# A change to a kernel

A Trainium2 kernel in raw Bass. Each change is traced through the code before it is run; then its result is given, and at the end why.

## The inputs

The reference program's inputs, by name, type and shape:

~~~text
x: float32 [8, 100, 256]
ctx_2048: float32 [8, 1444, 256]
mask_1xSxS2_ff0: float32 [1, 100, 1444]
g_xattn: float32 [2]
g_ffn: float32 [2]
L0_xattn_Wq: float32 [256, 2048]
L0_xattn_bq: float32 [2048]
L0_xattn_Wk: float32 [256, 512]
L0_xattn_bk: float32 [512]
L0_xattn_Wv: float32 [256, 512]
L0_xattn_bv: float32 [512]
L0_xattn_Wo: float32 [2048, 256]
L0_xattn_qn_w: float32 [128]
L0_xattn_kn_w: float32 [128]
L0_ffn_gate_weight: float32 [8, 256]
L0_ffn_wi: float32 [8, 256, 1024]
L0_ffn_wo: float32 [8, 1024, 256]
L1_xattn_Wq: float32 [256, 256]
L1_xattn_bq: float32 [256]
L1_xattn_Wkv: float32 [256, 512]
L1_xattn_bkv: float32 [512]
L1_xattn_Wp: float32 [256, 256]
L1_xattn_bp: float32 [256]
L1_ffn_Wr: float32 [8, 256]
L1_ffn_Wg: float32 [8, 176, 256]
L1_ffn_Wu: float32 [8, 176, 256]
L1_ffn_Wd: float32 [8, 256, 176]
L1_ffn_Wsg: float32 [352, 256]
L1_ffn_Wsu: float32 [352, 256]
L1_ffn_Wsd: float32 [256, 352]
~~~

## The kernel

This version passes the check below. Parts that the changes do not touch are left out, as marked.

~~~python
from contextlib import ExitStack
import numpy as np
import concourse.bass as bass
from concourse import mybir
F32 = mybir.dt.float32
BF16 = mybir.dt.bfloat16
I16 = mybir.dt.int16
I32 = mybir.dt.int32
ALU = mybir.AluOpType
ACT = mybir.ActivationFunctionType
AX = mybir.AxisListType
P = 128
BANK = 512
B = 8
S = 100
T = B * S
NT = -(-T // P)
TR = T - (NT - 1) * P
SE = 1444
D = 256
DC = D // P
LN_EPS = 1e-5
RMS_EPS = 1e-6
HUGE = 3.0e38
ROUND = 12582912.0
class Space:
# ... lines 27 to 33 left out
    def sb(self, name, shape, dt=F32):
        return self.ctx.enter_context(self.nc.sbuf_tensor(f"{self.stage}_{name}", shape, dt))
    def ps(self, name, shape, dt=F32):
        return self.ctx.enter_context(self.nc.psum_tensor(f"{self.stage}_{name}", shape, dt))
    def sem(self, name):
        self.sems.append(self.nc.alloc_semaphore(f"{self.stage}_{name}"))
        return self.sems[-1]
class Chain:
    def __init__(self, eng, sem, base=0):
        self.eng, self.sem, self.base, self.n = eng, sem, base, 0
    def __call__(self, ins):
        self.n += 1
        ins.then_inc(self.sem, 1)
        self.eng.wait_ge(self.sem, self.base + self.n)
def wait_apart(eng, sem, value, passed):
    eng.wait_ge(sem, value)
    eng.sem_inc(passed, 1)
# ... lines 51 to 60 left out
        sp = Space(nc, ctx, "const")
        zeroed, zeroedb, made = sp.sem("zeroed"), sp.sem("zeroedb"), sp.sem("made")
        block = ctx.enter_context(nc.Block())
        @block.gpsimd
        def _(pool):
            make_identity(pool, ident, zeroed, made)
            make_identity(pool, identb, zeroedb, made)
            pool.memset(ones[:, :], 1.0).then_inc(made, 1)
def layer_norm(nc, stage, ident, x_src, add_src, gate, x_dst, xnT, xrow=None):
    with ExitStack() as ctx:
        sp = Space(nc, ctx, stage)
        x = xrow if xrow is not None else sp.sb("x", [P, NT, D])
        sq = sp.sb("sq", [P, NT, D])
        add = sp.sb("add", [P, NT, D]) if add_src is not None else None
# ... lines 75 to 79 left out
        dve_own, sqrted, normed, turned, evac, stored, var_ready = (
            sp.sem(n) for n in ("dve_own", "sqrted", "normed", "turned", "evac", "stored", "var_ready"))
        block = ctx.enter_context(nc.Block())
# ... lines 83 to 85 left out
        def _(sp_):
# ... lines 87 to 101 left out
        def _(act):
            if add is not None:
                act.wait_ge(loaded, 16 * n_loads)
                act.activation(g[:, 1:2], g[:, 0:1], ACT.Tanh).then_inc(tanhed, 1)
            if xnT is not None:
                act.wait_ge(var_ready, 1)
                act.activation(stat[:, 2, :], stat[:, 1, :], ACT.Sqrt).then_inc(sqrted, 1)
        @block.vector
        def _(dve):
# ... lines 111 to 142 left out
        def _(pe):
            if xnT is None:
                return
            pe.wait_ge(normed, 1)
            for j in range(4):
                c, n0 = j // 2, 4 * (j % 2)
                tiles = range(n0, min(n0 + 4, NT))
                for n in tiles:
                    rows = P if n < NT - 1 else TR
                    at = (n - n0) * P
                    mm = pe.transpose(xt[j][:, at:at + rows], x[0:rows, n, c * P:(c + 1) * P],
                                      ident[0:rows, 0:rows])
                mm.then_inc(turned, 1)
NH, NKV, HD = 16, 4, 128
KC = -(-SE // P)
KR = SE - (KC - 1) * P
SOFT = float(HD) ** -0.5
def attention0(nc, ident, xnT, ctxT, mask, Wq, bq, Wk, bk, Wv, bv, Wo, qn_w, kn_w, out):
# ... lines 161 to 163 left out
    NJ = 8
    NSQ = KC * NKV + NH
    TG = 4
    NG = KC // TG
    rows_of = lambda c: P if c < KC - 1 else KR
    with ExitStack() as ctx:
        sp = Space(nc, ctx, "a0")
        wq = sp.sb("wq", [P, DC, NH * HD])
# ... lines 172 to 174 left out
        bk_all = sp.sb("bk", [P, NKV * HD])
        bv_all = sp.sb("bv", [P, NKV * HD])
        bq_all = sp.sb("bq", [S, NH, HD])
        qn_col = sp.sb("qn", [P, 2])
        kn_col = sp.sb("kn", [P, 1])
        maskt = sp.sb("mask", [S, SE])
        xb = sp.sb("xb", [P, DC, S])
        cx = sp.sb("ctx", [P, DC, SE])
        krow = sp.sb("krow", [P, KC, NKV * HD])
        KT = sp.sb("KT", [P, NKV, SE])
        V = sp.sb("V", [P, KC, NKV * HD])
        QO = sp.sb("QO", [P, NH, S])
        orow = sp.sb("orow", [S, NH, HD])
        prob = sp.sb("prob", [S, 2, SE])
        PT = sp.sb("PT", [P, NG, TG * S])
        kstat = sp.sb("kstat", [P, 4, KC * NKV])
        qstat = sp.sb("qstat", [S, 4, NH])
        soft = sp.sb("soft", [S, 4, NH])
        junk = sp.sb("junk", [P, NJ, HD])
        ores = sp.sb("ores", [S, D])
        psum = sp.ps("banks", [P, 8, BANK])
        flat = psum[:, :, :].rearrange("p b n -> p (b n)")
        bank = [psum[:, i, :] for i in range(8)]
        SB = [bank[0:3], bank[3:6]]
# ... lines 199 to 212 stand in the diff
        def _(sync):
            sync.dma_start(wk[:, :, :], Wk.rearrange("(c p) n -> p c n", p=P)).then_inc(weights, 16)
            sync.dma_start(wv[:, :, :], Wv.rearrange("(c p) n -> p c n", p=P)).then_inc(weights, 16)
            sync.dma_start(bk_all[:, :], bk.to_broadcast([P, NKV * HD])).then_inc(weights, 16)
            sync.dma_start(bv_all[:, :], bv.to_broadcast([P, NKV * HD])).then_inc(weights, 16)
            sync.dma_start(wq[:, :, :], Wq.rearrange("(c p) n -> p c n", p=P)).then_inc(weights, 16)
            sync.dma_start(bq_all[:, :, :].rearrange("p h d -> p (h d)"), bq.to_broadcast([S, NH * HD])).then_inc(weights, 16)
            sync.dma_start(qn_col[:, 0:1], qn_w).then_inc(weights, 16)
            sync.dma_start(kn_col[:, :], kn_w).then_inc(weights, 16)
            sync.dma_start(maskt[:, :], mask).then_inc(weights, 16)
            sync.dma_start(wo[:, :, :], Wo.rearrange("(h p) n -> p h n", p=P)).then_inc(weights, 16)
            def batch(b):
                sync.wait_ge(kv_ready, 2 * KC * b)
                sync.dma_start(cx[:, :, :], ctxT[:, :, bass.ds(b * SE, SE)].rearrange("c p n -> p c n")).then_inc(ctx_in, 16)
                sync.wait_ge(q_ready, 4 * b)
                sync.dma_start(xb[:, :, :], xnT[:, :, bass.ds(b * S, S)]).then_inc(x_in, 16)
            sync.dma_start(cx[:, :, :], ctxT[:, :, 0:SE].rearrange("c p n -> p c n")).then_inc(ctx_in, 16)
            sync.dma_start(xb[:, :, :], xnT[:, :, 0:S]).then_inc(x_in, 16)
            with sync.Fori(0, B - 1) as b:
                batch(b + 1)
                sync.wait_ge(wo_evac, b + 1)
                sync.dma_start(out[b], ores[:, :]).then_inc(stored, 16)
# ... lines 235 to 279 stand in the diff
                    at, w = parts[n]
                    mm = pe.matmul(SB[h % 2][n][0:S, 0:w], QO[:, h, :], KT[:, h // G, at:at + w],
                                   start=True, stop=True)
                    if n == NP - 1:
                        mm.then_inc(s_ready, 1)
                def turn(h, g):
                    if g == 0:
                        pe.wait_ge(exp_done, NH * b + h + 1)
                    pe.wait_ge(pt_evac, NG * NH * b + NG * h + g)
                    for j in range(TG):
                        c = TG * g + j
                        n = rows_of(c)
                        mm = pe.transpose(BPT[0:n, j * S:(j + 1) * S], prob[:, h % 2, c * P:c * P + n],
                                          ident[0:S, 0:S])
                    mm.then_inc(pt_ready, 1)
# ... lines 295 to 322 left out
                for n in range(4):
                    for h in range(4):
                        mm = pe.transpose(bank[n][:, h * S:(h + 1) * S], orow[:, 4 * n + h, :], ident[0:S, 0:S])
                    mm.then_inc(ot_ready, 1)
                pe.wait_ge(ot_evac, 4 * (b + 1))
                for h in range(NH):
                    mm = pe.matmul(bank[4][0:S, 0:D], QO[:, h, :], wo[:, h, :], start=(h == 0), stop=(h == NH - 1))
                mm.then_inc(wo_ready, 1)
        @block.vector
        def _(dve):
            own0 = Chain(dve, own_)
            own0(dve.memset(kstat[:, :, :], 1.0))
            dve.wait_ge(weights, N_WEIGHTS)
# ... lines 336 to 347 stand in the diff
                        if c == 0:
# ... lines 349 to 380 stand in the diff
                        wait_apart(dve, pt_ready, NG * NH * b + NG * (h - 1), passed)
                    dve.tensor_tensor_reduce(prob[:, h % 2, :], score_of[h % 2], maskt[:, :], 1.0, -HUGE,
                                             ALU.add, ALU.max, soft[:, 0, h:h + 1]).then_inc(max_found, 1)
                    dve.wait_ge(max_found, NH * b + h + 1)
                    dve.tensor_scalar(soft[:, 1, h:h + 1], soft[:, 0, h:h + 1], -1.0, None,
                                      ALU.mult).then_inc(max_done, 1)
                maximum(0)
                maximum(1)
                for h in range(NH):
                    dve.wait_ge(pt_ready, NG * NH * b + NG * h + 2)
# ... lines 391 to 394 left out
                    dve.wait_ge(pv_done, NG * NH * b + NG * (h + 1))
                    dve.wait_ge(sum_turned, NH * b + h + 1)
                    dve.tensor_scalar(orow[:, h, :], BO[0:S, 0:HD], soft[:, 3, h:h + 1], None,
                                      ALU.mult).then_inc(o_evac, 1)
                    if h + 2 < NH:
                        maximum(h + 2)
                dve.wait_ge(wo_ready, b + 1)
                dve.wait_ge(stored, 16 * b)
                dve.tensor_copy(ores[:, :], bank[4][0:S, 0:D]).then_inc(wo_evac, 1)
        @block.scalar
# ... lines 405 to 440 stand in the diff
                                   accum_out=soft[:, 2, h:h + 1]).then_inc(exp_done, 1)
                exponential(0)
                for h in range(NH):
                    for g in (0, 2):
                        act.wait_ge(pt_ready, NG * NH * b + NG * h + g + 1)
                        act.wait_ge(pv_done, NG * NH * b + max(NG * (h - 1) + g + 1, 0))
                        if g < NG - 1:
                            act.copy(PT[:, g, :], BPT[:, 0:TG * S]).then_inc(pt_evac, 1)
                            if h + 1 < NH:
                                exponential(h + 1)
# ... lines 451 to 460 left out
def route(sp, own, pe_logits, exped, logits, gate, small, top, E, index_weight):
# ... lines 462 to 464 left out
    wide = [P, NT, E]
# ... lines 466 to 484 left out
def moe0(nc, ident, ones, xnT, xrow, gateT, wi, wo, out):
    HC = I0 // P
    W4 = 4 * CAP
    with ExitStack() as ctx:
        sp = Space(nc, ctx, "m0")
        gw = sp.sb("gw", [P, DC, E0])
        before = sp.sb("before", [P, P])
# ... lines 492 to 504 left out
        psum = sp.ps("banks", [P, 8, BANK])
        bank = [psum[:, i, :] for i in range(8)]
# ... lines 507 to 512 left out
        passed = sp.sem("passed")
        block = ctx.enter_context(nc.Block())
# ... lines 515 to 517 left out
        def _(pool):
            pool.memset(before[:, :], 1.0).then_inc(pool_own, 1)
            pool.iota(slot_no[:, :], [[1, CAP]], 0, 0, allow_small_or_imprecise_dtypes=True).then_inc(set_up, 1)
            pool.iota(index_weight[:, :, :], [[0, NT], [-1, E0]], E0, 0,
                      allow_small_or_imprecise_dtypes=True).then_inc(set_up, 1)
            pool.memset(gate[:, 0], 0.0).then_inc(set_up, 1)
            pool.wait_ge(pool_own, 1)
            pool.affine_select(out=before[:, :], in_=before[:, :], compare_op=ALU.is_gt, fill=0.0, base=0,
                               pattern=[[1, P]], channel_multiplier=-1).then_inc(set_up, 1)
        @block.sync
        def _(sync):
# ... lines 529 to 543 left out
        def _(dve):
# ... lines 545 to 566 left out
            for j in range(4):
                k, half = j // 2, j % 2
# ... lines 569 to 588 left out
        def _(act):
            act.wait_ge(to_exp, 1)
            act.activation(gate[:, 2], gate[:, 2], ACT.Exp).then_inc(exp_done, 1)
            with act.Fori(0, E0 // 2) as i:
                for j in range(2):
                    if j == 0:
                        act.wait_ge(e_ready, 2 * i)
                    for half in range(2):
                        act.wait_ge(h_ready, 4 * i + 2 * j + half + 1)
                        act.activation(hid[:, j, 4 * half:4 * half + 4, :].rearrange("p c s -> p (c s)"),
                                       bank[half + 2 * j][:, 0:W4], ACT.Gelu).then_inc(gelu_done, 1)
# ... lines 600 to 666 left out
def moe1(nc, ident, xnT, WrT, Wgu, Wd, out):
    FN = F1 // FC1
    with ExitStack() as ctx:
        sp = Space(nc, ctx, "m1")
# ... lines 671 to 681 left out
        psum = sp.ps("banks", [P, 8, BANK])
        bank = [psum[:, i, :] for i in range(8)]
# ... lines 684 to 687 left out
        passed = sp.sem("passed")
        logits = bank[0][:, 0:NT * E1].rearrange("p (n e) -> p n e", n=NT)
        NQ = FN * 2
        block = ctx.enter_context(nc.Block())
        @block.gpsimd
        def _(pool):
            pool.iota(index_weight[:, :, :], [[0, NT], [-1, E1]], E1, 0,
                      allow_small_or_imprecise_dtypes=True).then_inc(set_up, 1)
            pool.memset(gate[:, 0], 0.0).then_inc(set_up, 1)
            pool.memset(weight[:, :, E1:NX1], 1.0).then_inc(set_up, 1)
            pool.memset(acc[:, :, :], 0.0).then_inc(set_up, 1)
        @block.sync
        def _(sync):
# ... lines 701 to 713 left out
        def _(act):
# ... lines 715 to 727 left out
        def _(dve):
# ... lines 729 to 735 left out
            with dve.Fori(0, NX1 // 2) as i:
# ... lines 737 to 739 left out
                for j in range(2):
                    for q in range(NQ):
                        c, half = q // 2, q % 2
# ... lines 743 to 760 left out
        def _(pe):
# ... lines 762 to 769 left out
            with pe.Fori(0, NX1 // 2) as i:
                for j in range(2):
                    pe.wait_ge(w_in, 64 * i + 32 * (j + 1))
                    for q in range(NQ):
                        c, half = q // 2, q % 2
# ... lines 775 to 791 left out
H1, HD1 = 16, 16
F16 = mybir.dt.float16
NR = 4
RK = B * SE // NR
CH = -(-RK // P)
CR = RK - (CH - 1) * P
NM = -(-RK // BANK)
LW = RK - (NM - 1) * BANK
LCH = -(-LW // P)
LN255 = float(np.log(255.0))
QT1 = T // P
NMAIN = H1 * QT1
# ... lines 804 to 810 stand in the diff
        w = sp.sb("w", [P, DC, 2 * C])
        bias = sp.sb("bias", [P, 2 * C])
# ... lines 813 to 835 stand in the diff
        width = [BANK] * (NM - 1) + [LW]
        @block.sync
        def _(sync):
            sync.dma_start(w[:, :, :], Wkv.rearrange("(c p) n -> p c n", p=P)).then_inc(w_in, 16)
            sync.dma_start(bias[:, :], bkv.to_broadcast([P, 2 * C])).then_inc(w_in, 16)
            with sync.Fori(0, NR) as r:
                for m in range(NM):
                    sync.wait_ge(cx_used, NM * r + m + 1)
                    at = m * BANK
                    sync.dma_start(cx[:, :, at:at + width[m]],
# ... lines 846 to 852 stand in the diff
                            "a r q n -> (a r) q n")
                        sync.dma_start(dst, kT[32 * i:32 * i + 32, m % 2, :, 0:width[m]]).then_inc(stored_k[m % 2], 16)
# ... lines 855 to 864 stand in the diff
        def _(pool):
            pool.tensor_copy(id16[:, :], ident[:, :]).then_inc(id_done, 1)
# ... lines 867 to 908 stand in the diff
            mm.then_inc(vt_ready, 1)
            pe.wait_ge(vd_done, 1)
            for k in range(DC):
                mm = pe.matmul(xps[:, 1, k * P:(k + 1) * P], ones[:, :], vdiag[:, k, :], start=True, stop=True)
# ... lines 913 to 960 stand in the diff
            own(dve.tensor_reduce(vcol[:, :, 0], xps[:, 0, 0:C].rearrange("p (k n) -> p k n", k=DC), AX.X, ALU.max))
            own(dve.tensor_scalar(vcol[:, :, 1], vcol[:, :, 0], 1.0 / 127.0, 1e-8, ALU.mult, ALU.max))
            dve.nop().then_inc(sv_done, 1)
            own(dve.reciprocal(vcol[:, :, 2], vcol[:, :, 1]))
            for k in range(DC):
                i = dve.tensor_scalar(vdiag[:, k, :], ident[:, :], vcol[:, k, 2:3], None, ALU.mult)
                own(i)
# ... lines 968 to 984 stand in the diff
    with ExitStack() as ctx:
        sp = Space(nc, ctx, "q1")
        w = sp.sb("w", [P, DC, C])
        bias = sp.sb("bias", [P, C])
        q = sp.sb("q", [P, NT, C])
        st = sp.sb("st", [P, 4, NT, H1])
        nsq_t = sp.sb("nsq_t", [P, H1, QT1])
        qrep = sp.sb("qrep", [P, NT, H1, 8, HD1], F16)
        qT = sp.sb("qT", [P, 2, T], F16)
        id16 = sp.sb("id16", [P, P], F16)
        psum = sp.ps("qp", [P, 4, BANK])
        tps = [sp.ps(f"tp{i}", [P, T], F16) for i in range(2)]
        names = ("w_in", "q_ready", "q_evac", "own", "rep", "turned", "t_evac", "stored", "id_done", "nsq")
        (w_in, q_ready, q_evac, own_, rep, turned, t_evac, stored, id_done, nsq) = (
            sp.sem(n) for n in names)
        stored_q = [sp.sem(f"stored_q{i}") for i in range(2)]
        block = ctx.enter_context(nc.Block())
        rows_of = lambda n: P if n < NT - 1 else TR
        @block.sync
        def _(sync):
            sync.dma_start(w[:, :, :], Wq.rearrange("(c p) n -> p c n", p=P)).then_inc(w_in, 16)
            sync.dma_start(bias[:, :], bq.to_broadcast([P, C])).then_inc(w_in, 16)
            sync.wait_ge(nsq, 1)
            sync.dma_start(nsq_dram, nsq_t[:, :, :].rearrange("p h n -> p (h n)")).then_inc(stored, 16)
            sync.dma_start(nsql_dram, st[0:TR, 3, NT - 1, :]).then_inc(stored, 16)
            for h in range(H1):
                sync.wait_ge(t_evac, h + 1)
                sync.dma_start(q_dram[h], qT[:, h % 2, :]).then_inc(stored_q[h % 2], 16)
            sync.wait_ge(stored, 32)
            for i in range(2):
                sync.wait_ge(stored_q[i], 16 * H1 // 2)
        @block.gpsimd
        def _(pool):
            pool.tensor_copy(id16[:, :], ident[:, :]).then_inc(id_done, 1)
            pool.memset(q[:, NT - 1, :], 0.0).then_inc(id_done, 1)
        @block.tensor
        def _(pe):
# ... lines 1022 to 1039 left out
        def _(act):
            for h in range(H1):
                act.wait_ge(turned, h + 1)
                if h >= 2:
                    act.wait_ge(stored_q[h % 2], 16 * (h // 2))
                act.copy(qT[:, h % 2, :], tps[h % 2][:, :]).then_inc(t_evac, 1)
        @block.vector
        def _(dve):
# ... lines 1048 to 1070 left out
def attention1(nc, ident, q_dram, nsq_dram, nsql_dram, k_dram, v_dram, sv_dram, Wp, bp, out):
    C = H1 * HD1
# ... lines 1073 to 1079 left out
    with ExitStack() as ctx:
        sp = Space(nc, ctx, "a1")
        kb = sp.sb("kb", [P, 2, RK], F16)
# ... lines 1083 to 1103 left out
        psum = sp.ps("banks", [P, 8, BANK])
# ... lines 1105 to 1111 left out
        passed, q_cleared = sp.sem("passed"), sp.sem("q_cleared")
# ... lines 1113 to 1115 left out
        block = ctx.enter_context(nc.Block())
# ... lines 1117 to 1397 left out
    xa, xb, xc = (dram(f"x_{n}", (T, D)) for n in "abc")
# ... lines 1399 to 1402 left out
    v_dram = dram("v_int", (H1, P, NR * CH, HD1), BF16)
    sv_dram = dram("v_scale", (H1 * HD1, 1))
    with ExitStack() as ctx:
        sp = Space(nc, ctx, "all")
        ident, ones, xnT = sp.sb("ident", [P, P]), sp.sb("ones", [P, P]), sp.sb("xnT", [P, DC, T])
# ... lines 1408 to 1454 left out
~~~

## The check

Each version is built for the chip and then run in the instruction-level simulator with its race detector on. The run must end, and the outputs must be finite and agree with the reference within bounds. A version can fail by a data race, a semaphore race, a deadlock, NaN or inf, wrong values, a read of memory that it has not written, or a refusal by the build. The simulator fills memory that was never written with NaN and refuses most reads of bytes that still belong to an earlier tile.

## Change 1, to the kernel above

~~~diff
--- before.py
+++ after.py
@@ -199,14 +199,19 @@
         score_of = [flat[0:S, 0:SE], flat[0:S, 3 * BANK:3 * BANK + SE]]
         BPT, BO = bank[6], bank[7]
         names = ("weights", "ctx_in", "x_in", "kv_ready", "kv_evac", "squared", "k_var",
-                 "k_sd", "k_rs", "k_norm", "kt_ready", "kt_evac", "q_ready", "q_evac", "q_var", "q_sd",
-                 "q_rs", "q_norm", "qt_ready", "qt_evac", "s_ready", "max_found", "max_done", "sum_turned", "exp_done", "pt_ready", "pt_evac",
+                 "k_sd", "k_rs", "k_norm", "turned", "turned_evac", "q_ready", "q_evac", "q_var", "q_sd",
+                 "q_rs", "q_norm", "s_ready", "max_found", "max_done", "sum_turned", "exp_done", "pt_ready", "pt_evac",
                  "pv_done", "o_evac", "ot_ready", "ot_evac", "wo_ready", "wo_evac", "stored", "set_up", "own")
-        (weights, ctx_in, x_in, kv_ready, kv_evac, squared, k_var, k_sd, k_rs, k_norm, kt_ready,
-         kt_evac, q_ready, q_evac, q_var, q_sd, q_rs, q_norm, qt_ready, qt_evac, s_ready, max_found, max_done, sum_turned,
+        (weights, ctx_in, x_in, kv_ready, kv_evac, squared, k_var, k_sd, k_rs, k_norm, turned,
+         turned_evac, q_ready, q_evac, q_var, q_sd, q_rs, q_norm, s_ready, max_found, max_done, sum_turned,
          exp_done, pt_ready, pt_evac, pv_done, o_evac, ot_ready, ot_evac, wo_ready, wo_evac, stored, set_up,
          own_) = (sp.sem(n) for n in names)
         passed = sp.sem("passed")
+        after = [[(False, c - 2)] if c >= 2 else [] for c in range(KC + 2)]
+        for n in range(4):
+            after[3 + n // 2].append((True, n))
+        units = [u for step in after for u in step]
+        NUNIT = len(units)
         N_WEIGHTS = 16 * 10
         block = ctx.enter_context(nc.Block())
         @block.sync
@@ -235,45 +240,62 @@
             sync.wait_ge(wo_evac, B)
             sync.dma_start(out[B - 1], ores[:, :]).then_inc(stored, 16)
             sync.wait_ge(stored, 16 * B)
+        @block.gpsimd
+        def _(pool):
+            with pool.Fori(0, B) as b:
+                for c in range(KC):
+                    n = rows_of(c)
+                    wait_apart(pool, k_rs, KC * b + c + 1, passed)
+                    for g in range(NKV):
+                        i = pool.tensor_scalar(krow[0:n, c, g * HD:(g + 1) * HD], krow[0:n, c, g * HD:(g + 1) * HD],
+                                               kstat[0:n, 3, c * NKV + g:c * NKV + g + 1], 0.0, ALU.mult, ALU.add)
+                    i.then_inc(k_norm, 1)
         @block.tensor
         def _(pe):
             pe.wait_ge(weights, N_WEIGHTS)
             with pe.Fori(0, B) as b:
+                pe.wait_ge(x_in, 16 * (b + 1))
+                for n in range(4):
+                    for k in range(DC):
+                        mm = pe.matmul(bank[n][0:S, :], xb[:, k, :], wq[:, k, n * BANK:(n + 1) * BANK],
+                                       start=(k == 0), stop=(k == DC - 1))
+                    mm.then_inc(q_ready, 1)
                 pe.wait_ge(ctx_in, 16 * (b + 1))
-                for c in range(KC):
+                def project(c):
                     n = rows_of(c)
                     for j, w in enumerate((wk, wv)):
                         if c < 3:
                             pe.wait_ge(wo_evac, b)
+                            pe.wait_ge(q_evac, 4 * b + (1 if c + j == 0 else 4))
                         else:
                             pe.wait_ge(kv_evac, 2 * KC * b + 2 * (c - 3) + j + 1)
                         for k in range(DC):
                             mm = pe.matmul(SB[j][c % 3][0:n, :], cx[:, k, c * P:c * P + n], w[:, k, :],
                                            start=(k == 0), stop=(k == DC - 1))
                         mm.then_inc(kv_ready, 1)
-                pe.wait_ge(x_in, 16 * (b + 1))
-                pe.wait_ge(kv_evac, 2 * KC * (b + 1))
-                for n in range(4):
-                    for k in range(DC):
-                        mm = pe.matmul(bank[n][0:S, :], xb[:, k, :], wq[:, k, n * BANK:(n + 1) * BANK],
-                                       start=(k == 0), stop=(k == DC - 1))
-                    mm.then_inc(q_ready, 1)
-                for c in range(KC):
-                    n = rows_of(c)
-                    wait_apart(pe, k_norm, KC * b + c + 1, passed)
-                    if c >= 2:
-                        wait_apart(pe, kt_evac, KC * b + c - 1, passed)
-                    for g in range(NKV):
-                        mm = pe.transpose(bank[4 + c % 2][:, g * P:g * P + n], krow[0:n, c, g * HD:(g + 1) * HD],
-                                          ident[0:n, 0:n])
-                    mm.then_inc(kt_ready, 1)
-                pe.wait_ge(q_norm, b + 1)
-                for n in range(4):
-                    for h in range(4):
-                        mm = pe.transpose(bank[n][:, h * S:(h + 1) * S], orow[:, 4 * n + h, :], ident[0:S, 0:S])
-                    mm.then_inc(qt_ready, 1)
-                pe.wait_ge(qt_evac, 4 * (b + 1))
-                pe.wait_ge(kt_evac, KC * (b + 1))
+                def transpose(unit):
+                    queries, m = unit
+                    i = units.index(unit)
+                    if i >= 2:
+                        wait_apart(pe, turned_evac, NUNIT * b + i - 1, passed)
+                    to = bank[6 + i % 2]
+                    if queries:
+                        pe.wait_ge(q_norm, b + 1)
+                        for h in range(4):
+                            mm = pe.transpose(to[:, h * S:(h + 1) * S], orow[:, 4 * m + h, :], ident[0:S, 0:S])
+                    else:
+                        n = rows_of(m)
+                        wait_apart(pe, k_norm, KC * b + m + 1, passed)
+                        for g in range(NKV):
+                            mm = pe.transpose(to[:, g * P:g * P + n], krow[0:n, m, g * HD:(g + 1) * HD],
+                                              ident[0:n, 0:n])
+                    mm.then_inc(turned, 1)
+                for c in range(len(after)):
+                    if c < KC:
+                        project(c)
+                    for unit in after[c]:
+                        transpose(unit)
+                pe.wait_ge(turned_evac, NUNIT * (b + 1))
                 def scores(h, n):
                     if n == 0 and h >= 2:
                         pe.wait_ge(max_done, NH * b + h - 1)
@@ -336,12 +358,18 @@
             own0(dve.tensor_scalar(qn_col[:, 1:2], qn_col[:, 0:1], SOFT, None, ALU.mult))
             dve.nop().then_inc(set_up, 1)
             with dve.Fori(0, B) as b:
-                if True:
-                    for c in range(KC):
+                dve.wait_ge(ot_ready, 4 * b)
+                for n in range(4):
+                    dve.wait_ge(q_ready, 4 * b + n + 1)
+                    dve.tensor_tensor(orow[:, 4 * n:4 * n + 4, :],
+                                      bank[n][0:S, :].rearrange("p (h d) -> p h d", h=4),
+                                      bq_all[:, 4 * n:4 * n + 4, :], ALU.add).then_inc(q_evac, 1)
+                for c in range(KC + 2):
+                    if c < KC:
                         n = rows_of(c)
                         dve.wait_ge(kv_ready, 2 * KC * b + 2 * c + 1)
                         if c == 0:
-                            dve.wait_ge(kt_ready, KC * b)
+                            dve.wait_ge(turned, NUNIT * b)
                         dve.tensor_tensor(krow[0:n, c, :], SB[0][c % 3][0:n, :], bk_all[0:n, :],
                                           ALU.add).then_inc(kv_evac, 1)
                         dve.wait_ge(kv_ready, 2 * KC * b + 2 * c + 2)
@@ -349,32 +377,26 @@
                             dve.wait_ge(pv_done, NG * NH * b)
                         dve.tensor_tensor(V[0:n, c, :], SB[1][c % 3][0:n, :], bv_all[0:n, :],
                                           ALU.add).then_inc(kv_evac, 1)
-                dve.wait_ge(squared, NSQ * b + KC * NKV)
-                dve.tensor_scalar(kstat[:, 1, :], kstat[:, 0, :], 1.0 / HD, RMS_EPS, ALU.mult,
-                                  ALU.add).then_inc(k_var, 1)
-                dve.wait_ge(ot_ready, 4 * b)
-                for n in range(4):
-                    dve.wait_ge(q_ready, 4 * b + n + 1)
-                    dve.tensor_tensor(orow[:, 4 * n:4 * n + 4, :],
-                                      bank[n][0:S, :].rearrange("p (h d) -> p h d", h=4),
-                                      bq_all[:, 4 * n:4 * n + 4, :], ALU.add).then_inc(q_evac, 1)
-                dve.wait_ge(k_sd, b + 1)
-                dve.reciprocal(kstat[:, 3, :], kstat[:, 2, :]).then_inc(k_rs, 1)
-                dve.wait_ge(k_rs, b + 1)
-                for c in range(KC):
-                    n = rows_of(c)
-                    for g in range(NKV):
-                        i = dve.tensor_scalar(krow[0:n, c, g * HD:(g + 1) * HD], krow[0:n, c, g * HD:(g + 1) * HD],
-                                              kstat[0:n, 3, c * NKV + g:c * NKV + g + 1], None, ALU.mult)
-                    i.then_inc(k_norm, 1)
-                dve.wait_ge(squared, NSQ * (b + 1))
-                dve.tensor_scalar(qstat[:, 1, :], qstat[:, 0, :], 1.0 / HD, RMS_EPS, ALU.mult,
-                                  ALU.add).then_inc(q_var, 1)
-                dve.wait_ge(q_sd, b + 1)
-                dve.reciprocal(qstat[:, 3, :], qstat[:, 2, :]).then_inc(q_rs, 1)
-                dve.wait_ge(q_rs, b + 1)
-                dve.tensor_tensor(orow[:, :, :], orow[:, :, :], qstat[:, 3, :].unsqueeze(2).to_broadcast([S, NH, HD]),
-                                  ALU.mult).then_inc(q_norm, 1)
+                    if c >= 2:
+                        at = (slice(0, rows_of(c - 2)), slice((c - 2) * NKV, (c - 1) * NKV))
+                        dve.wait_ge(k_sd, KC * b + c - 1)
+                        dve.reciprocal(kstat[at[0], 3, at[1]], kstat[at[0], 2, at[1]]).then_inc(k_rs, 1)
+                    if 1 <= c <= KC:
+                        at = (slice(0, rows_of(c - 1)), slice((c - 1) * NKV, c * NKV))
+                        dve.wait_ge(squared, NSQ * b + NH + c * NKV)
+                        dve.tensor_scalar(kstat[at[0], 1, at[1]], kstat[at[0], 0, at[1]], 1.0 / HD, RMS_EPS, ALU.mult,
+                                          ALU.add).then_inc(k_var, 1)
+                    if c == 0:
+                        dve.wait_ge(squared, NSQ * b + NH)
+                        dve.tensor_scalar(qstat[:, 1, :], qstat[:, 0, :], 1.0 / HD, RMS_EPS, ALU.mult,
+                                          ALU.add).then_inc(q_var, 1)
+                    if c == 1:
+                        dve.wait_ge(q_sd, b + 1)
+                        dve.reciprocal(qstat[:, 3, :], qstat[:, 2, :]).then_inc(q_rs, 1)
+                        dve.wait_ge(q_rs, b + 1)
+                        dve.tensor_tensor(orow[:, :, :], orow[:, :, :],
+                                          qstat[:, 3, :].unsqueeze(2).to_broadcast([S, NH, HD]),
+                                          ALU.mult).then_inc(q_norm, 1)
                 def maximum(h):
                     wait_apart(dve, s_ready, NH * b + h + 1, passed)
                     if h >= 2:
@@ -405,36 +427,40 @@
         def _(act):
             act.wait_ge(set_up, 1)
             with act.Fori(0, B) as b:
-                for c in range(KC):
-                    n = rows_of(c)
-                    act.wait_ge(kv_evac, 2 * KC * b + 2 * c + 1)
-                    for g in range(NKV):
-                        m = c * NKV + g
-                        if m >= NJ:
-                            act.wait_ge(squared, NSQ * b + m - NJ + 1)
-                        act.activation(junk[0:n, m % NJ, :], krow[0:n, c, g * HD:(g + 1) * HD], ACT.Square,
-                                       accum_out=kstat[0:n, 0, m:m + 1]).then_inc(squared, 1)
-                act.wait_ge(k_var, b + 1)
-                act.activation(kstat[:, 2, :], kstat[:, 1, :], ACT.Sqrt).then_inc(k_sd, 1)
                 for h in range(NH):
                     if h % 4 == 0:
                         act.wait_ge(q_evac, 4 * b + h // 4 + 1)
-                    m = KC * NKV + h
-                    act.wait_ge(squared, NSQ * b + m - NJ + 1)
-                    act.activation(junk[0:S, m % NJ, :], orow[:, h, :], ACT.Square,
+                    act.wait_ge(squared, NSQ * b + max(h - NJ + 1, 0))
+                    act.activation(junk[0:S, h % NJ, :], orow[:, h, :], ACT.Square,
                                    accum_out=qstat[:, 0, h:h + 1]).then_inc(squared, 1)
-                act.wait_ge(q_var, b + 1)
-                act.activation(qstat[:, 2, :], qstat[:, 1, :], ACT.Sqrt).then_inc(q_sd, 1)
-                for c in range(KC):
-                    n = rows_of(c)
-                    act.wait_ge(kt_ready, KC * b + c + 1)
-                    act.activation(KT[:, :, c * P:c * P + n],
-                                   bank[4 + c % 2].rearrange("p (g n) -> p g n", g=NKV)[:, :, 0:n],
-                                   ACT.Copy, scale=kn_col[:, 0:1]).then_inc(kt_evac, 1)
-                for n in range(4):
-                    act.wait_ge(qt_ready, 4 * b + n + 1)
-                    act.activation(QO[:, 4 * n:4 * n + 4, :].rearrange("p h s -> p (h s)"), bank[n][:, 0:4 * S],
-                                   ACT.Copy, scale=qn_col[:, 1:2]).then_inc(qt_evac, 1)
+                for c in range(len(after)):
+                    if c < KC:
+                        n = rows_of(c)
+                        act.wait_ge(kv_evac, 2 * KC * b + 2 * c + 1)
+                        for g in range(NKV):
+                            m = c * NKV + g
+                            act.wait_ge(squared, NSQ * b + NH + m - NJ + 1)
+                            act.activation(junk[0:n, (NH + m) % NJ, :], krow[0:n, c, g * HD:(g + 1) * HD], ACT.Square,
+                                           accum_out=kstat[0:n, 0, m:m + 1]).then_inc(squared, 1)
+                    if c == 0:
+                        act.wait_ge(q_var, b + 1)
+                        act.activation(qstat[:, 2, :], qstat[:, 1, :], ACT.Sqrt).then_inc(q_sd, 1)
+                    if 1 <= c <= KC:
+                        at = (slice(0, rows_of(c - 1)), slice((c - 1) * NKV, c * NKV))
+                        act.wait_ge(k_var, KC * b + c)
+                        act.activation(kstat[at[0], 2, at[1]], kstat[at[0], 1, at[1]], ACT.Sqrt).then_inc(k_sd, 1)
+                    for queries, m in after[c]:
+                        i = units.index((queries, m))
+                        act.wait_ge(turned, NUNIT * b + i + 1)
+                        if queries:
+                            act.activation(QO[:, 4 * m:4 * m + 4, :].rearrange("p h s -> p (h s)"),
+                                           bank[6 + i % 2][:, 0:4 * S], ACT.Copy, scale=qn_col[:, 1:2]
+                                           ).then_inc(turned_evac, 1)
+                        else:
+                            n = rows_of(m)
+                            act.activation(KT[:, :, m * P:m * P + n],
+                                           bank[6 + i % 2].rearrange("p (g n) -> p g n", g=NKV)[:, :, 0:n],
+                                           ACT.Copy, scale=kn_col[:, 0:1]).then_inc(turned_evac, 1)
                 def exponential(h):
                     act.wait_ge(max_done, NH * b + h + 1)
                     act.activation(prob[:, h % 2, :], prob[:, h % 2, :], ACT.Exp, bias=soft[:, 1, h:h + 1],
@@ -804,7 +830,9 @@
 NLEFT = H1 // 4
 NTILE = NMAIN + NLEFT
 def kv1(nc, ident, identb, ones, ctxT, Wkv, bkv, k_dram, v_dram, sv_dram):
-    rows_of = lambda c: P if c < CH - 1 else CR
+    NPAIR = (CH + 1) // 2
+    assert CH % 2 == 1 and NPAIR == 2 * NM
+    shape_of = lambda u: (P, 2) if u < NPAIR - 1 else (CR, 1)
     C = H1 * HD1
     with ExitStack() as ctx:
         sp = Space(nc, ctx, "kv")
@@ -813,23 +841,25 @@
         cx = sp.sb("ctx", [P, DC, RK])
         vrow = sp.sb("vrow", [P, NR * CH, C])
         vint = sp.sb("vint", [P, H1, NR * CH, HD1], BF16)
-        kb = sp.sb("kb", [P, 2, C])
-        kst = sp.sb("kst", [P, 2, 3, H1])
-        khat = sp.sb("khat", [P, 2, C])
-        ksplit = sp.sb("ksplit", [P, 2, H1, 2, HD1], F16)
+        kb = sp.sb("kb", [P, 2, 2 * C])
+        kst = sp.sb("kst", [P, 2, 3, 2 * H1])
+        khat = sp.sb("khat", [P, 2, 2 * C])
+        ksplit = sp.sb("ksplit", [P, 2, 2, H1, 2, HD1], F16)
         kT = sp.sb("kT", [P, 2, 4, BANK], F16)
         vmax = sp.sb("vmax", [P, C])
         vcol = sp.sb("vcol", [P, DC, 3])
         vdiag = sp.sb("vdiag", [P, DC, P])
         vsc = sp.sb("vsc", [P, C])
         id16 = sp.sb("id16", [P, P], F16)
-        psum = sp.ps("kvp", [P, 3, BANK])
-        tps = [sp.ps(f"tp{i}", [P, 4, P], F16) for i in range(3)]
+        kps = sp.ps("kp", [P, 2, 2, C])
+        vps = sp.ps("vp", [P, 2, 2, C])
+        tps = sp.ps("tp", [P, 2, 2, 4, P], F16)
         xps = sp.ps("xp", [P, 2, BANK])
-        names = ("w_in", "cx_used", "kv_ready", "kv_evac", "own", "split", "turned", "t_evac",
-                  "vm_ready", "vt_ready", "vd_done", "vs_ready", "stored", "id_done", "v_done", "sv_done")
-        (w_in, cx_used, kv_ready, kv_evac, own_, split, turned, t_evac, vm_ready, vt_ready,
+        names = ("w_in", "cx_used", "kv_ready", "k_evac", "v_evac", "own", "khat_done", "hi_done", "split",
+                 "turned", "t_evac", "vm_ready", "vt_ready", "vd_done", "vs_ready", "stored", "id_done", "v_done", "sv_done")
+        (w_in, cx_used, kv_ready, k_evac, v_evac, own_, khat_done, hi_done, split, turned, t_evac, vm_ready, vt_ready,
          vd_done, vs_ready, stored, id_done, v_done, sv_done) = (sp.sem(n) for n in names)
+        passed = sp.sem("passed")
         cx_in = [sp.sem(f"cx_in{m}") for m in range(NM)]
         stored_k = [sp.sem(f"stored_k{i}") for i in range(2)]
         block = ctx.enter_context(nc.Block())
@@ -846,7 +876,7 @@
                                    ctxT[:, :, bass.ds(r * RK + at, width[m])].rearrange("c p n -> p c n")
                                    ).then_inc(cx_in[m], 16)
                 for m in range(NM):
-                    sync.wait_ge(t_evac, CH * r + min(4 * (m + 1), CH))
+                    sync.wait_ge(t_evac, NPAIR * r + 2 * (m + 1))
                     for i in range(4):
                         dst = k_dram.rearrange("(q i) (g r) n -> i g r q n", i=4, g=NR)
                         dst = dst[i, bass.ds(r, 1), :, :, m * BANK:m * BANK + width[m]].rearrange(
@@ -855,10 +885,12 @@
             sync.wait_ge(sv_done, 1)
             sync.dma_start(sv_dram.rearrange("(c p) a -> p c a", p=P), vcol[:, :, 1:2],
                            allow_slow_non_contiguous=True).then_inc(stored, 16)
-            sync.wait_ge(v_done, 1)
-            sync.dma_start(v_dram.rearrange("h p c d -> p h (c d)"),
-                           vint[:, :, :, :].rearrange("p h c d -> p h (c d)")).then_inc(stored, 16)
-            sync.wait_ge(stored, 32)
+            for j in range(NR):
+                sync.wait_ge(v_done, j + 1)
+                at = slice(j * CH, (j + 1) * CH)
+                sync.dma_start(v_dram[:, :, at, :].rearrange("h p c d -> p h (c d)"),
+                               vint[:, :, at, :].rearrange("p h c d -> p h (c d)")).then_inc(stored, 16)
+            sync.wait_ge(stored, 16 * (NR + 1))
             for i in range(2):
                 sync.wait_ge(stored_k[i], 16 * 4 * NR * NM // 2)
         @block.gpsimd
@@ -867,42 +899,62 @@
             for r in range(NR):
                 i = pool.memset(vrow[:, (r + 1) * CH - 1, :], 0.0)
             i.then_inc(id_done, 1)
+            pool.wait_ge(w_in, 32)
+            pool.wait_ge(id_done, 2)
+            def lower(r, u):
+                n, count = shape_of(u)
+                kh = khat[0:n, u % 2, 0:count * C].rearrange("p (c h d) -> p c h d", c=count, h=H1)
+                pool.wait_ge(hi_done, NPAIR * r + u + 1)
+                for c in range(count):
+                    i = pool.tensor_tensor(ksplit[0:n, u % 2, c, :, 1, :], kh[:, c], ksplit[0:n, u % 2, c, :, 0, :],
+                                           ALU.subtract)
+                i.then_inc(split, 1)
+            with pool.Fori(0, NR) as r:
+                for u in range(NPAIR):
+                    n, count = shape_of(u)
+                    v = vrow[0:n, bass.ds(r * CH + 2 * u, count), :]
+                    wait_apart(pool, kv_ready, NPAIR * r + u + 1, passed)
+                    pool.tensor_tensor(v, vps[0:n, u % 2, 0:count, :],
+                                       bias[0:n, C:2 * C].unsqueeze(1).to_broadcast([n, count, C]),
+                                       ALU.add).then_inc(v_evac, 1)
+                    if u:
+                        lower(r, u - 1)
+                lower(r, NPAIR - 1)
         @block.tensor
         def _(pe):
             pe.nop().then_inc(cx_used, NM)
             pe.wait_ge(w_in, 32)
             pe.wait_ge(id_done, 2)
             with pe.Fori(0, NR) as r:
-                def turn(c):
-                    n = rows_of(c)
-                    pe.wait_ge(split, CH * r + c + 1)
-                    if c < 3:
-                        pe.wait_ge(t_evac, CH * r)
-                    else:
-                        pe.wait_ge(t_evac, CH * r + c - 2)
-                    for q in range(4):
-                        mm = pe.transpose(tps[c % 3][:, q, 0:n],
-                                          ksplit[0:n, c % 2, 4 * q:4 * q + 4].rearrange("p h s d -> p (h s d)"),
-                                          id16[0:n, 0:n])
+                def turn(u):
+                    n, count = shape_of(u)
+                    wait_apart(pe, split, NPAIR * r + u + 1, passed)
+                    wait_apart(pe, t_evac, NPAIR * r + max(u - 1, 0), passed)
+                    for c in range(count):
+                        for q in range(4):
+                            mm = pe.transpose(tps[:, u % 2, c, q, 0:n],
+                                              ksplit[0:n, u % 2, c, 4 * q:4 * q + 4].rearrange("p h s d -> p (h s d)"),
+                                              id16[0:n, 0:n])
                     mm.then_inc(turned, 1)
-                for c in range(CH):
-                    n = rows_of(c)
-                    if c % 4 == 0:
-                        pe.wait_ge(cx_in[c // 4], 16 * (r + 1))
-                    if c < 3:
-                        pe.wait_ge(kv_evac, CH * r)
-                    else:
-                        pe.wait_ge(kv_evac, CH * r + c - 2)
-                    for k in range(DC):
-                        mm = pe.matmul(psum[0:n, c % 3, :], cx[:, k, c * P:c * P + n], w[:, k, :],
-                                       start=(k == 0), stop=(k == DC - 1))
+                for u in range(NPAIR):
+                    n, count = shape_of(u)
+                    if u % 2 == 0:
+                        pe.wait_ge(cx_in[u // 2], 16 * (r + 1))
+                    pe.wait_ge(k_evac, NPAIR * r + max(u - 1, 0))
+                    pe.wait_ge(v_evac, NPAIR * r + max(u - 1, 0))
+                    for c in range(count):
+                        at = (2 * u + c) * P
+                        for bank, cols in ((kps, slice(0, C)), (vps, slice(C, 2 * C))):
+                            for k in range(DC):
+                                mm = pe.matmul(bank[0:n, u % 2, c, :], cx[:, k, at:at + n], w[:, k, cols],
+                                               start=(k == 0), stop=(k == DC - 1))
                     mm.then_inc(kv_ready, 1)
-                    if c % 4 == 3 or c == CH - 1:
+                    if u % 2 == 1:
                         pe.nop().then_inc(cx_used, 1)
-                    if c >= 2:
-                        turn(c - 2)
-                turn(CH - 2)
-                turn(CH - 1)
+                    if u >= 2:
+                        turn(u - 2)
+                turn(NPAIR - 2)
+                turn(NPAIR - 1)
             pe.wait_ge(vm_ready, 1)
             for k in range(DC):
                 mm = pe.transpose(xps[:, 0, k * P:(k + 1) * P], vmax[:, k * P:(k + 1) * P], ident[:, :])
@@ -913,48 +965,55 @@
             mm.then_inc(vs_ready, 1)
         @block.scalar
         def _(act):
+            def out_of_psum(r, u):
+                n, count = shape_of(u)
+                m = u // 2
+                if u % 2 == 0:
+                    act.wait_ge(stored_k[m % 2], 16 * 4 * (NM // 2 * r + m // 2))
+                act.wait_ge(turned, NPAIR * r + u + 1)
+                at = (u % 2) * 2 * P
+                act.copy(kT[:, m % 2, :, at:at + count * n].rearrange("p q (c n) -> p c q n", c=count),
+                         tps[:, u % 2, 0:count, :, 0:n]).then_inc(t_evac, 1)
             with act.Fori(0, NR) as r:
-                for c in range(CH):
-                    n = rows_of(c)
-                    m = c // 4
-                    if c % 4 == 0:
-                        act.wait_ge(stored_k[m % 2], 16 * 4 * (NM // 2 * r + m // 2))
-                    act.wait_ge(turned, CH * r + c + 1)
-                    at = (c % 4) * P
-                    act.copy(kT[:, m % 2, :, at:at + n], tps[c % 3][:, :, 0:n]).then_inc(t_evac, 1)
+                for u in range(NPAIR):
+                    n, count = shape_of(u)
+                    act.wait_ge(khat_done, NPAIR * r + u + 1)
+                    act.wait_ge(turned, NPAIR * r + max(u - 1, 0))
+                    act.copy(ksplit[0:n, u % 2, 0:count, :, 0, :].rearrange("p c h d -> p (c h) d"),
+                             khat[0:n, u % 2, 0:count * C].rearrange("p (g d) -> p g d", d=HD1)).then_inc(hi_done, 1)
+                    if u >= 2:
+                        out_of_psum(r, u - 2)
+                out_of_psum(r, NPAIR - 2)
+                out_of_psum(r, NPAIR - 1)
         @block.vector
         def _(dve):
-            wide = lambda n: [n, H1, HD1]
-            heads = lambda ap: ap.rearrange("p (h d) -> p h d", h=H1)
             dve.wait_ge(w_in, 32)
+            OWN = 5
+            with dve.Fori(0, NR) as r:
+                own = Chain(dve, own_, (OWN * NPAIR) * r)
+                for u in range(NPAIR):
+                    n, count = shape_of(u)
+                    b, H = u % 2, count * H1
+                    k_, st, kh = kb[0:n, b, 0:count * C], kst[0:n, b], khat[0:n, b, 0:count * C]
+                    by_head = lambda ap: ap.rearrange("p (h d) -> p h d", d=HD1)
+                    dve.wait_ge(kv_ready, NPAIR * r + u + 1)
+                    i = dve.tensor_tensor(k_.rearrange("p (c n) -> p c n", c=count), kps[0:n, b, 0:count, :],
+                                          bias[0:n, 0:C].unsqueeze(1).to_broadcast([n, count, C]), ALU.add)
+                    i.then_inc(k_evac, 1)
+                    dve.wait_ge(k_evac, NPAIR * r + u + 1)
+                    own(dve.tensor_reduce(st[:, 0, 0:H], by_head(k_), AX.X, ALU.max, apply_absolute_value=True))
+                    own(dve.tensor_scalar(st[:, 1, 0:H], st[:, 0, 0:H], 1.0 / 127.0, 1e-8, ALU.mult, ALU.max))
+                    own(dve.reciprocal(st[:, 2, 0:H], st[:, 1, 0:H]))
+                    own(dve.tensor_tensor(by_head(k_), by_head(k_),
+                                          st[:, 2, 0:H].unsqueeze(2).to_broadcast([n, H, HD1]), ALU.mult))
+                    own(dve.tensor_scalar(k_, k_, ROUND, ROUND, ALU.add, ALU.subtract))
+                    dve.wait_ge(split, NPAIR * r + max(u - 1, 0))
+                    dve.tensor_tensor(by_head(kh), by_head(k_),
+                                      st[:, 1, 0:H].unsqueeze(2).to_broadcast([n, H, HD1]),
+                                      ALU.mult).then_inc(khat_done, 1)
+            own = Chain(dve, own_, OWN * NPAIR * NR)
+            dve.wait_ge(v_evac, NR * NPAIR)
             dve.wait_ge(id_done, 2)
-            OWN = 8
-            with dve.Fori(0, NR) as r:
-                own = Chain(dve, own_, (OWN * CH) * r)
-                for c in range(CH):
-                    n, b = rows_of(c), c % 2
-                    k_, st, kh = kb[0:n, b, :], kst[0:n, b], khat[0:n, b, :]
-                    dve.wait_ge(kv_ready, CH * r + c + 1)
-                    own(dve.tensor_tensor(k_, psum[0:n, c % 3, 0:C], bias[0:n, 0:C], ALU.add))
-                    dve.tensor_tensor(vrow[0:n, bass.ds(r * CH + c, 1), :].rearrange("p a d -> p (a d)"),
-                                      psum[0:n, c % 3, C:2 * C], bias[0:n, C:2 * C], ALU.add).then_inc(kv_evac, 1)
-                    own(dve.tensor_reduce(st[:, 0, :], heads(k_), AX.X, ALU.max, apply_absolute_value=True))
-                    own(dve.tensor_scalar(st[:, 1, :], st[:, 0, :], 1.0 / 127.0, 1e-8, ALU.mult, ALU.max))
-                    own(dve.reciprocal(st[:, 2, :], st[:, 1, :]))
-                    own(dve.tensor_tensor(heads(k_), heads(k_), st[:, 2, :].unsqueeze(2).to_broadcast(wide(n)),
-                                          ALU.mult))
-                    own(dve.tensor_scalar(k_, k_, ROUND, ROUND, ALU.add, ALU.subtract))
-                    own(dve.tensor_tensor(heads(kh), heads(k_), st[:, 1, :].unsqueeze(2).to_broadcast(wide(n)),
-                                          ALU.mult))
-                    if c >= 2:
-                        dve.wait_ge(turned, CH * r + c - 1)
-                    else:
-                        dve.wait_ge(turned, CH * r)
-                    hi, lo = ksplit[0:n, b, :, 0, :], ksplit[0:n, b, :, 1, :]
-                    own(dve.tensor_copy(hi, heads(kh)))
-                    dve.tensor_tensor(lo, heads(kh), hi, ALU.subtract).then_inc(split, 1)
-            own = Chain(dve, own_, OWN * CH * NR)
-            dve.wait_ge(kv_evac, NR * CH)
             dve.tensor_reduce(vmax[:, :], vrow[:, :, :].rearrange("p c d -> p d c"), AX.X, ALU.max,
                               apply_absolute_value=True).then_inc(vm_ready, 1)
             dve.wait_ge(vt_ready, 1)
@@ -968,17 +1027,12 @@
             dve.nop().then_inc(vd_done, 1)
             dve.wait_ge(vs_ready, 1)
             own(dve.tensor_copy(vsc[:, :], xps[:, 1, 0:C]))
-            half = NR * CH // 2
-            for j in range(2):
-                v = vrow[:, j * half:(j + 1) * half, :]
-                own(dve.tensor_tensor(v, v, vsc[:, :].unsqueeze(1).to_broadcast([P, half, C]), ALU.mult))
-            for j in range(2):
-                v = vrow[:, j * half:(j + 1) * half, :]
-                i = dve.tensor_scalar(vint[:, :, j * half:(j + 1) * half, :].rearrange("p h c d -> p c h d"),
-                                      v.rearrange("p c (h d) -> p c h d", h=H1), ROUND, ROUND, ALU.add, ALU.subtract)
-                own(i)
-            dve.nop().then_inc(v_done, 1)
-            dve.nop().then_inc(own_, 1)
+            for j in range(NR):
+                v = vrow[:, j * CH:(j + 1) * CH, :]
+                own(dve.tensor_tensor(v, v, vsc[:, :].unsqueeze(1).to_broadcast([P, CH, C]), ALU.mult))
+                dve.tensor_scalar(vint[:, :, j * CH:(j + 1) * CH, :].rearrange("p h c d -> p c h d"),
+                                  v.rearrange("p c (h d) -> p c h d", h=H1), ROUND, ROUND, ALU.add,
+                                  ALU.subtract).then_inc(v_done, 1)
 def q1(nc, ident, xnT, Wq, bq, q_dram, nsq_dram, nsql_dram):
     C = H1 * HD1
     scale = float(HD1) ** -0.5
~~~

### Trace

1. The hunks, in order.
 - Attention0 names: `kt_*` and `qt_*` merge into `turned`, `turned_evac`; `after`, `units`, `NUNIT` are new.
 - Attention0 gpsimd and tensor: a new pool block scales `krow`; Q projection moves first; transposes use `bank[6 + i % 2]`.
 - Attention0 vector and scalar: `kstat`, `qstat`, `orow` work is interleaved per chunk; the `junk` index expressions are rewritten.
 - kv1 setup: chunks become pairs; `kb`, `kst`, `khat`, `ksplit` grow; PSUM becomes `kps`, `vps`, `tps`, `xps`; new semaphores.
 - kv1 sync: thresholds in pairs; V is stored in `NR` pieces.
 - kv1 gpsimd: evacuates `vps` into `vrow`, makes the low half of `ksplit`.
 - kv1 tensor, scalar, vector: pairwise projection, turning, evacuation; the V tail runs in `NR` pieces.

2. Attention0 units. KC = ceil(1444/128) = 12, so `after` has 14 entries and NUNIT = 12 + 4 = 16. Order: K0 at step 2; K1, Q0, Q1 at step 3; K2, Q2, Q3 at step 4; one K unit per later step up to K11 at step 13. PE and ScalarE both walk `after`, so both see the same index. Unit i ≥ 2 waits `turned_evac >= 16b + i - 1`, which is the evacuation of unit i-2, the last user of that bank. That closes the reuse.

3. Does the first trip of attention0 deadlock?
 - PE runs the Q matmuls. VectorE evacuates four into `orow`, then takes K0 after `kv_ready` 1. `project(0)` waits `q_evac >= 1` for j = 0 and 4 for j = 1; neither needs later VectorE work.
 - ScalarE squares 16 heads, then chunk 0 (squared = 20), and waits `q_var`. VectorE issues `q_var` at c = 0 after squared 16.
 - At c = 1 VectorE waits squared 20, gives `k_var` 1, then waits `q_sd` 1, which ScalarE gives at its c = 0.
 - At c = 2 VectorE waits `k_sd >= 1`, given by ScalarE at its c = 1 after `k_var` 1. The reciprocal gives `k_rs` 1, the pool gives `k_norm` 1, and PE turns K0.
 - Middle trip c = 6: `project(6)` waits `kv_evac >= 2*3+1 = 7`, chunk 3's K, already evacuated.
 - Last: at c = 13 VectorE waits `k_sd >= 12`; ScalarE gives the twelfth at c = 12, after `k_var` 12 from VectorE's c = 12. No cycle.

4. Attention0 banks and overwrites. `project` for c < 3 uses banks 0 to 5. Bank 0 needs `q_evac` 4b+1, and banks 1 and 2 come at c = 1, 2, behind the threshold of 4; bank 3 at c = 0, j = 1 also has 4. Bank 4 was read by `ores`, covered by `wo_evac >= b`. `krow` is rewritten after `turned >= 16b`, all transposes of the earlier batch. `xb` is reloaded after `q_ready >= 4(b+1)`, all its readers. The cross-batch release of banks 6 and 7 lies partly in omitted lines 295 to 322, so it is not decided here.

5. Attention0 pool operands: `krow` and `kstat` are `sp.sb`, so SBUF. The scalar `kstat[0:n, 3, ...]` is written by the reciprocal that posts `k_rs`, on the same rows. That access is legal and ordered.

6. kv1 sizes. RK = 11552/4 = 2888, CH = 23, CR = 72, NPAIR = 12, NM = 6, so `assert CH % 2 == 1 and NPAIR == 2 * NM` holds. LW = 328 = 256 + 72, which matches the last two units. The new buffers add 2048 + 384 + 2048 + 2048 = 6528 bytes per partition. The kv tensors come to 94208 (`vrow`) + 47104 (`vint`) + 23104 (`cx`) + 30744 for the rest = 195160. With ident, identb, ones and xnT at 7680 this is 202840, below about 208 KiB; omitted outer allocations cannot be added.

7. kv1 PSUM: `kps`, `vps` and `tps` are each 4096 bytes, two banks; `xps` is two more. The total is eight banks, which fits. Each `u % 2` slot is one whole bank. In it the c = 0 group finishes before the c = 1 group starts, in disjoint columns, so a cleared bit does no harm.

8. kv1 operand legality, engine by engine. VectorE reads `kps` with SBUF `bias`: one PSUM input, legal. ScalarE reads `tps`, PSUM, and writes `kT`: legal. The pool block has
 `pool.tensor_tensor(v, vps[0:n, u % 2, 0:count, :], bias[0:n, C:2 * C]...)`.
 Is `vps` perhaps in SBUF? It is `vps = sp.ps("vp", [P, 2, 2, C])`, and `Space.ps` enters `self.nc.psum_tensor`. PE also fills it by matmul, which can write PSUM only. So a GpSimd instruction has a PSUM input. The Trainium skill's page on PSUM states that GpSimd has no PSUM port and that the compiler back end's verifier refuses any GpSimd operation with a PSUM operand. The `pool` name comes from `@block.gpsimd`, so no engine choice can redirect it. In the replaced code the V addition was on `dve`, so this access is new.

9. Is the instruction really emitted? It stands in `pool.Fori(0, NR)` under `for u in range(NPAIR)` with no condition, so twelve copies are emitted whatever the schedule. The refusal does not depend on timing.

10. Remaining kv1 order, in case the build went on. VectorE writes `khat` for u after `split >= 12r + u - 1`, so u-2 was consumed by the pool, whose `hi_done` wait puts it after ScalarE's copy. ScalarE rewrites the high half after `turned >= 12r + u - 1`, which is unit u-2. The pool's low half waits `hi_done` u+1 and so follows that too. PE at u turns u-2, needing `split` u-1, which needs pool step u-1, fed by `kv_ready` u. This closes without a cycle.

11. kv1 counts: `Chain` steps per unit are reduce, scale, reciprocal, multiply, round = 5 = OWN, so the base after the loop is 5*12*4 = 240. `stored` gets 16 for the scale and 64 for V, and `16 * (NR + 1)` = 80. `stored_k[i]` is awaited at 16*4*4*3 = 768, half of 96 DMAs. All agree.

12. Weighing. The schedules and counts traced close on the printed lines, apart from those omitted. The one fault found is certain and met earliest: the GpSimd `tensor_tensor` with `vps` as a PSUM input, which the hardware does not permit. The forecast is a refusal at build, before any simulated run.

Verdict before the run: the build refuses it (chance of passing: 3 in 100).

### Result

The version was refused by the build.

~~~text
ValueError: I-3615 (InstTensorTensor): ins[0], tensor 'kv_vp', is in PSUM, which the Pool engine (nc.gpsimd) cannot read or write, and the compiler refuses it. Issue this instruction on nc.vector or nc.scalar, or give it a tensor in SBUF
  line 1506, in kernel: build_program(nc, args, out)
  line 1471, in build_program: kv1(nc, ident, identb, ones, a["ctxT"], a["Wkv1"], a["bkv1"], k_dram, v_dram, sv_dram)
  line 896, in kv1: @block.gpsimd
  line 917, in _: pool.tensor_tensor(v, vps[0:n, u % 2, 0:count, :],
~~~

## Trying a fix

Step 8 found this: the message's `ins[0]`, tensor `kv_vp`, is `vps`, read at line 917 inside the block opened at line 896. VectorE must do that addition, having PSUM access and taking `bias` elementwise, and must await the `vrow` memsets first.

~~~diff
--- before.py
+++ after.py
@@ -912,13 +912,5 @@
             with pool.Fori(0, NR) as r:
                 for u in range(NPAIR):
-                    n, count = shape_of(u)
-                    v = vrow[0:n, bass.ds(r * CH + 2 * u, count), :]
-                    wait_apart(pool, kv_ready, NPAIR * r + u + 1, passed)
-                    pool.tensor_tensor(v, vps[0:n, u % 2, 0:count, :],
-                                       bias[0:n, C:2 * C].unsqueeze(1).to_broadcast([n, count, C]),
-                                       ALU.add).then_inc(v_evac, 1)
-                    if u:
-                        lower(r, u - 1)
-                lower(r, NPAIR - 1)
+                    lower(r, u)
         @block.tensor
         def _(pe):
@@ -989,4 +981,5 @@
         def _(dve):
             dve.wait_ge(w_in, 32)
+            dve.wait_ge(id_done, 2)
             OWN = 5
             with dve.Fori(0, NR) as r:
@@ -1001,4 +994,7 @@
                                           bias[0:n, 0:C].unsqueeze(1).to_broadcast([n, count, C]), ALU.add)
                     i.then_inc(k_evac, 1)
+                    dve.tensor_tensor(vrow[0:n, bass.ds(r * CH + 2 * u, count), :], vps[0:n, b, 0:count, :],
+                                      bias[0:n, C:2 * C].unsqueeze(1).to_broadcast([n, count, C]),
+                                      ALU.add).then_inc(v_evac, 1)
                     dve.wait_ge(k_evac, NPAIR * r + u + 1)
                     own(dve.tensor_reduce(st[:, 0, 0:H], by_head(k_), AX.X, ALU.max, apply_absolute_value=True))
@@ -1014,5 +1010,4 @@
             own = Chain(dve, own_, OWN * NPAIR * NR)
             dve.wait_ge(v_evac, NR * NPAIR)
-            dve.wait_ge(id_done, 2)
             dve.tensor_reduce(vmax[:, :], vrow[:, :, :].rearrange("p c d -> p d c"), AX.X, ALU.max,
                               apply_absolute_value=True).then_inc(vm_ready, 1)
~~~

No pool instruction printed in `kv1` then names PSUM. `v_evac` still gets one increment per unit, 48 in all, and the addition stays outside `own`, so OWN = 5 holds. VectorE reaches it after `kv_ready` and before its wait on `split`, so PE's release of the bank closes no cycle. The refusal came before any simulated run, so a race in the rewritten `attention0` or in the remaining `kv1` handshakes could still be hidden; that is the main risk. Chance of passing: 76 in 100.

The patched version passed the check.

The pass confirms the cause and the repair; the patched version was not run on a chip. The patch cures the fault and gives up the Pool's share of the V addition beside VectorE. "VectorE must do that addition" is too strong: ScalarE could copy `vps` to SBUF for the Pool to add from. The moved `dve.wait_ge(id_done, 2)` was not tested alone; PE's own wait before its matmuls already orders the memsets.

## Why change 1 failed

GpSimd can neither read nor write PSUM; the rule is in the message and, in the same sense, in the Trainium skill's page on PSUM. Before the change the V bias addition stood on `dve`, which may take one tensor input from PSUM, and the Pool's instructions in `kv1` had only SBUF operands. The check fires while the instruction is built, so no semaphore value or schedule matters.

On a chip. The build refuses this version, so no program exists and nothing reaches a chip.

The trace in hindsight. The forecast of the trace was right, by the true cause. Step 8 decided it, and step 9 showed that the instruction is always emitted. The recounts agree: 16 units, 195160 bytes in the kv tensors, 6528 bytes of growth, 240 as the `Chain` base and 768 for `stored_k`. The refusal itself settled none of the ordering doubts. The cross-batch release of banks 6 and 7 in step 4 rested on left-out lines; the patched version keeps that code and passed the check with it. The outer allocations in step 6 were partly left out as well, and the size of `identb` was assumed there; the patched version adds no tensor and was built, so the space sufficed.

To carry over. When a change moves an operation to `gpsimd`, trace each operand to its allocation: one made with `sp.ps` is refused, so either the operation stays on VectorE or ScalarE, or one of them first copies the data to SBUF.
